# A change to a kernel

A Trainium2 kernel in raw Bass. Each change is traced through the code before it is run; then its result is given, and at the end why.

## The inputs

From the reference program:

~~~python
kernel_name = 'mk_hybrid_d1_jaxref_r8_485be2'
~~~

The reference program's inputs, by name, type and shape:

~~~text
L0_attn_a_x: float32 [16, 256, 128]
L0_attn_a_w_qkv: float32 [128, 384]
L0_attn_a_w_out: float32 [128, 128]
L0_attn_a_head_scales: float32 [8]
L0_attn_b_Wq: float32 [128, 128]
L0_attn_b_Wk: float32 [128, 128]
L0_attn_b_Wv: float32 [128, 128]
L0_ffn_Wr: float32 [8, 128]
L0_ffn_br: float32 [8]
L0_ffn_W1: float32 [8, 512, 128]
L0_ffn_b1: float32 [8, 512]
L0_ffn_W2: float32 [8, 128, 512]
L0_ffn_b2: float32 [8, 128]
L0_ffn_gamma: float32 [128]
L0_ffn_beta: float32 [128]
~~~

## The kernel

This version passes the check below. Parts that the changes do not touch are left out, as marked.

~~~python
from contextlib import ExitStack
import numpy as np
import concourse.bass as bass
from concourse import mybir
F32 = mybir.dt.float32
BF16 = mybir.dt.bfloat16
I32 = mybir.dt.int32
U32 = mybir.dt.uint32
ACT = mybir.ActivationFunctionType
ALU = mybir.AluOpType
AX = mybir.AxisListType
P = 128
# ... lines 13 to 36 left out
RAMP = 4
# ... lines 38 to 92 left out
class Waiting:
    def __init__(self, engine, semaphore):
        self.engine, self.semaphore = engine, semaphore
    def wait_ge(self, name, n, apart=False):
        if isinstance(n, At):
# ... lines 98 to 105 left out
def val(n):
    if not isinstance(n, At):
# ... lines 108 to 116 left out
def build(nc, x_in, w_a, w_o, wq_t, w_b, hs_in, wr, br, wall, gamma, beta, consts, counts, id_in, pads, out):
    with ExitStack() as ctx:
# ... lines 119 to 133 left out
        earlier = sb("earlier", [P, P], BF16)
# ... lines 135 to 271 left out
        def attention_steps(eng, li, step, tiles_done):
            early = 1 - li
            def one(s, m, on_):
                s = s + early
                def more(*turns):
                    if isinstance(s, int) and TAIL <= s < TAIL + len(turns):
                        tiles_done(turns[s - TAIL])
                step(s, m + early, [k + early for k in on_], more)
            steps(eng, STAGES_OF[li], one, RAMP if li else 0)
        def nothing(*turns):
            pass
        def settled(li, s):
            return li in SETTLED and (not isinstance(s, int) or SETTLED[li] <= s < TABLE_AT)
# ... lines 285 to 301 left out
        def pool_rstd(pool, which, pre, v, slot):
# ... lines 303 to 306 left out
            half = halfm[:, which, :] if isinstance(which, slice) else halfm[:, 0, :]
# ... lines 308 to 352 left out
        def both_norms(li, b, V, on_):
            which = ([CN] if COMBINE in on_ and li else []) + ([LN] if NORM in on_ else [])
            return which and slice(which[0], which[-1] + 1), V[0] - RAMP if li else V[1]
        def misc(li, name, n, rows=P, at=0):
            return pX[BANK[li][name]][0:rows, at:at + n]
        def act_attention(act, li, tiles_done, tiles=None):
# ... lines 359 to 362 left out
            def step(s, m, on_, more, gap=nothing):
                b, sl, V = names(li, s, m)
                if li and isinstance(s, int) and s == RAMP:
# ... lines 366 to 414 left out
                def norm():
                    if NORM in on_:
                        act.wait_ge("lnT_ps", V[1] - RING)
                        pre, v = ("n", V[1] - (RAMP - 1) * li)
                        if li and isinstance(s, int) and s < RAMP:
# ... lines 420 to 553 left out
        def sp_attention(sp, li, tiles_done, tiles=None):
# ... lines 555 to 558 left out
            def step(s, m, on_, more):
# ... lines 560 to 567 left out
                if STACK in on_:
# ... lines 569 to 571 left out
                    if isinstance(s, int) and s < STACK + RING:
# ... lines 573 to 582 left out
                if isinstance(s, int) and s == TABLE_AT + 1:
# ... lines 584 to 589 left out
                if PROJECT in on_:
                    i2 = sl[2]
                    sp.wait_ge("part3", V[2], apart=True)
                    if not isinstance(s, int) or b[2] >= RING:
# ... lines 594 to 610 left out
                step(2, 2, [COMBINE], nothing)
                step(3, 3, [COMBINE], nothing)
                step(3, 3, [PROJECT], nothing)
            attention_steps(sp, li, step, tiles_done)
        def idle_products(n, bank=pS[1]):
            for _ in range(n):
                nc.tensor.matmul(bank[:, :].rearrange("p (a w) -> p a w", a=4), identb[:, :],
                                 onesb[:, :].unsqueeze(1).to_broadcast([P, 4, P]), start=True, stop=True)
        def pe_attention(pe, li, tiles_done, tiles=None):
            L = LAYERS[li]
            H, hd, G, NB, R = L["H"], L["hd"], L["groups"], L["banks"], L["rows"]
            e0, g0, o0 = counts_of(li)
            OUT, RTE = OUTPUT[li], ROUTE[li]
            def mask(dst, m):
                nc.tensor.matmul(dst, identb[:, :], m, start=True, stop=False, skip_group_check=True)
            def step(s, m, on_, more, gap=nothing):
                if on_ == [SEND[li]]:
                    return
                def first_table():
                    if isinstance(s, int) and s == TABLE_AT:
                        pe.wait_ge("max_read", counts_of(li + 1)[0])
                        table(pe, li, 0, pM[0])
                b, sl, V = names(li, s, m)
                if li and isinstance(s, int) and s == RAMP:
                    pe.wait_ge("ones_set", 3)
                if li and isinstance(s, int) and s == RAMP + 1:
                    pe.wait_ge("ysum_sb", NJ)
                if li == 0 and isinstance(s, int) and s == MAXIMA:
                    pe.wait_ge("ones_set", 2)
                    pe.wait_ge("consts_made", 1)
                def count(k, back=0):
                    n = b[k] - back + (B * li + 1)
                    return min(n, B * (li + 1)) if isinstance(n, int) else n
                def start_idle(n):
                    if li == 0 and isinstance(s, int) and s < MAXIMA:
                        idle_products(n)
                def exp_bank(st, g, k):
                    if st not in on_:
                        return
                    c, heads = score_banks(L, g)[k]
                    pe.wait_ge("exp_done", e0 + (b[st] * G + g) * NB + k - 1)
                    if k == 0 and g == 0:
                        if isinstance(s, int) and st == EXPS and s == MAXIMA + B:
                            idle_products(7 - 2 * li, pM[1])
                        pe.wait_ge(f"m_in{sl[st]}", nth(b[st], sl[st], li) * 32)
                    dst = pS[(g * NB + k) % 2]
                    if c == "wide":
                        mask(dst[:, :].rearrange("p (a w) -> p a w", a=2)[:, :, 0:P], maske_n[:, 0:2, :])
                        kc, q0, w = 0, 0, T
                    elif c == "narrow":
                        mask(dst[:, :], maske_n[:, :, :].rearrange("p a q -> p (a q)"))
                        kc, q0, w = 1, P, P
                    else:
                        kc, q0, w = c, 0, T
                    for i, h in enumerate(heads):
                        mm = nc.tensor.matmul(dst[:, i * w:(i + 1) * w],
                                              kst[0:R + 2, sl[st], h, kc * P:(kc + 1) * P],
                                              qst[0:R + 2, sl[st], h, q0:q0 + w],
                                              start=not L["causal"], stop=True, skip_group_check=True)
                    mm.then_inc(s_("exp_ps"), 1)
                def max_bank(g, k):
                    if MAXIMA not in on_:
                        return
                    c, heads = score_banks(L, g)[k]
                    pe.wait_ge("max_read", e0 + (b[4] * G + g) * NB + k - 1)
                    if k == 0 and g == 0:
                        pe.wait_ge(f"st_in{sl[4]}", stacked(b[4], sl[4], li))
                    dst = pM[(g * NB + k) % 2]
                    if c == "wide":
                        mask(dst[:, :].rearrange("p (a w) -> p a w", a=2)[:, :, P:T], maskm_n[:, 0:2, :])
                        qc, w = 1, T
                    elif c == "narrow":
                        mask(dst[:, :], maskm_n[:, :, :].rearrange("p a q -> p (a q)"))
                        qc, w = 0, P
                    else:
                        qc, w = c, T
                    for i, h in enumerate(heads):
                        mm = nc.tensor.matmul(dst[:, i * w:(i + 1) * w], qst[0:R, sl[4], h, qc * P:(qc + 1) * P],
                                              kst[0:R, sl[4], h, 0:w],
                                              start=not L["causal"], stop=True, skip_group_check=True)
# ... lines 691 to 696 stand in the diff
                        exp_bank(EXPS, g - 1, k)
                def weigh(st, g, kc):
                    if st not in on_:
                        return
                    bank, half = (g, 0) if G == 2 else (g // 2, g % 2)
                    slot = 4 * g if G == 2 else half * 8 + bank * 4
                    if kc == 0:
                        pe.wait_ge("exp_done", e0 + (b[st] * G + g + 1) * NB)
                        if g == 0:
                            pe.wait_ge("v_sb", V[st])
                        if half == 0:
                            pe.wait_ge("o_sb", o0 + (b[st] - 1) * 2 + bank + 1)
                    for j in range(4):
                        at, src = 0, prob[:, g % 2]
                        if not L["causal"]:
                            rhs = src[:, 2 * kc + j // 2, (j % 2) * T:(j % 2 + 1) * T]
                        elif kc == 0:
                            rhs = src[:, j // 2, (j % 2) * T:(j % 2 + 1) * T]
                        else:
                            rhs, at = src[:, 2, j * P:(j + 1) * P], P
                        mm = nc.tensor.matmul(pO[bank][32 * j:32 * j + 32, at:T], vaug[:, sl[st], kc, slot + j, :], rhs,
                                              start=(kc == 0 and half == 0), stop=(kc == QC - 1 and half == G // 2 - 1),
                                              skip_group_check=True)
                    if kc == QC - 1:
                        mm.then_inc(s_("av_done"), 1)
                def transposes(name, src):
                    for c in range(QC):
                        tr = nc.tensor.transpose(misc(li, name, P, at=c * P), src(c), ident)
                    return tr
                def ln_columns():
                    pe.wait_ge("m_lo", count(EXPS))
                    if PROJECT in on_:
                        pe.wait_ge("ln_ready", V[2])
                        transposes("lnT", lambda c: ln[:, sl[2], c, :]).then_inc(s_("lnT_ps"), 1)
                        start_idle(1)
                def input_columns():
                    if li:
                        pe.wait_ge("v_sb", count(4))
                    else:
                        pe.wait_ge("lnT_sb", count(2))
                    if RTE in on_:
                        pe.wait_ge("t_ready", V[RTE])
                        transposes("tT", lambda c: row[:, sl[RTE], c, 0, 0:P]).then_inc(s_("tT_ps"), 1)
                def queries_keys():
                    if li:
                        pe.wait_ge("rank_read", count(RTE, 1))
                    else:
                        pe.wait_ge("on_done", count(OUT))
                    if PROJECT in on_:
                        pe.wait_ge("lnT_sb", V[2])
                        for a in range(2):
                            mm = nc.tensor.matmul(misc(li, "qk", 2 * T)[:, a * T:(a + 1) * T], wqkv[li][:, a, :],
                                                  lnT[:, sl[2], :], start=(a == 0), stop=False,
                                                  skip_group_check=True)
                        mm.then_inc(s_("qk_ps"), 1)
                        start_idle(2)
                def less(i):
                    if PROJECT in on_:
                        pe.wait_ge(f"part{i}", V[2])
                        nc.tensor.matmul(misc(li, "qk", 2 * T), minusb[:, :], parts[:, sl[2], :, i - 1, :],
                                         start=False, stop=True, skip_group_check=True).then_inc(s_(f"less{i}"), 1)
                        start_idle(2)
                def values():
                    if li:
                        pe.wait_ge("lnT_sb", count(2))
                    else:
                        pe.wait_ge("lg_done", count(RTE))
                    if MAXIMA in on_:
                        pe.wait_ge("lnT_sb", V[4])
                        for c in range(QC):
                            mm = nc.tensor.matmul(misc(li, "v", P, at=c * P), lnT[:, sl[4], c * P:(c + 1) * P],
                                                  wqkv[li][:, 2, :], start=True, stop=True)
                        mm.then_inc(s_("v_ps"), 1)
                def logits():
                    pe.wait_ge("tT_sb", count(RTE))
                    if RTE in on_:
                        pe.wait_ge("tT_sb", V[RTE])
                        for c in range(QC):
                            mm = nc.tensor.matmul(misc(li, "lg", E, at=c * E), tT[:, sl[RTE], c * P:(c + 1) * P],
                                                  wrs[:, :], start=True, stop=True)
# ... lines 777 to 803 left out
                def ranks():
                    if li:
                        if isinstance(s, int) and s == MAXIMA + B + 1:
                            idle_products(6, pM[1])
# ... lines 808 to 827 left out
                def results_product():
                    if OUT in on_:
                        if isinstance(s, int):
# ... lines 831 to 871 left out
                    weigh(LAST, 2, 0)
                    weigh(LAST, 2, 1)
                    max_bank(0, 2)
                    ln_columns()
                    exp_bank(LAST, 3, 2)
                    max_bank(0, 3)
                    exp_bank(LAST, 3, 3)
                    queries_keys()
                    values()
                    max_bank(1, 0)
                    max_bank(1, 1)
                    weigh(LAST, 3, 0)
                    weigh(LAST, 3, 1)
                    exp_bank(EXPS, 0, 0)
                    max_bank(1, 2)
                    exp_bank(EXPS, 0, 1)
                    max_bank(1, 3)
                    input_columns()
                    exp_bank(EXPS, 0, 2)
                    max_bank(2, 0)
                    less(1)
                    exp_bank(EXPS, 0, 3)
                    max_bank(2, 1)
                    logits()
                    max_bank(2, 2)
                    exp_bank(EXPS, 1, 0)
                    exp_bank(EXPS, 1, 1)
                    max_bank(2, 3)
                    less(2)
                    tokens_back(0)
                    max_bank(3, 0)
                    exp_bank(EXPS, 1, 2)
                    weigh(EXPS, 0, 0)
                    weigh(EXPS, 0, 1)
                    exp_bank(EXPS, 1, 3)
                    max_bank(3, 1)
                    tokens_back(1)
                    exp_bank(EXPS, 2, 0)
                    max_bank(3, 2)
                    exp_bank(EXPS, 2, 1)
                    weigh(EXPS, 1, 0)
                    weigh(EXPS, 1, 1)
                    max_bank(3, 3)
                    exp_bank(EXPS, 2, 2)
                    exp_bank(EXPS, 2, 3)
                    ranks()
                elif li == 0:
                    more(1, 1)
                    banks(0, 0)
                    tokens_back(None)
                    maxima_rows()
                    banks(0, 1)
                    weigh(LAST, 0, 0)
                    ln_columns()
                    banks(0, 2)
                    weigh(LAST, 0, 1)
                    max_bank(1, 0)
                    input_columns()
                    more(1, 1)
                    exp_bank(EXPS, 0, 0)
                    queries_keys()
                    weigh(LAST, 1, 0)
                    logits()
                    first_table()
                    more(1, 1)
                    banks(1, 1)
                    values()
                    less(1)
                    weigh(LAST, 1, 1)
                    results_columns()
                    more(1, 0)
                    banks(1, 2)
                    results_product()
                    less(2)
                    more(1, 0)
                    ranks()
                elif isinstance(s, int) and s == RAMP:
                    def two_banks(i):
                        for k in range(2 * i, 2 * i + 2):
                            max_bank(k // NB, k % NB)
                    step(3, 3, [PROJECT], nothing, two_banks)
                    for i in range(3, 6):
                        if i == 5:
                            idle_products(12)
                        two_banks(i)
                    ln_columns()
                    two_banks(6)
                    queries_keys()
                    values()
                    max_bank(3, 2)
                    less(1)
                    max_bank(3, 3)
                    less(2)
                    idle_products(8)
                    pe.wait_ge("part3", V[2])
                else:
                    more(2)
                    banks(0, 0)
                    maxima_rows()
                    banks(0, 1)
                    weigh(LAST, 2, 0)
                    banks(0, 2)
                    ln_columns()
                    gap(0)
                    banks(0, 3)
                    weigh(LAST, 2, 1)
                    max_bank(1, 0)
                    queries_keys()
                    gap(1)
                    exp_bank(EXPS, 0, 0)
                    banks(1, 1)
                    values()
                    weigh(LAST, 3, 0)
                    banks(1, 2)
                    less(1)
                    gap(2)
                    banks(1, 3)
                    input_columns()
                    more(1)
                    weigh(LAST, 3, 1)
                    banks(2, 0)
                    weigh(EXPS, 0, 0)
                    logits()
                    more(1)
                    banks(2, 1)
                    less(2)
                    first_table()
                    tokens_back(0)
                    banks(2, 2)
                    weigh(EXPS, 0, 1)
                    banks(2, 3)
                    banks(3, 0)
                    tokens_back(1)
                    banks(3, 1)
                    weigh(EXPS, 1, 0)
                    banks(3, 2)
                    banks(3, 3)
                    weigh(EXPS, 1, 1)
                    ranks()
            if li:
                tiles.upto(NJ - 4)
                tiles.first_half()
                step(2, 2, [PROJECT], nothing, lambda i: (tiles.second_half, tiles.first_half)[i % 2]())
                tiles.rest()
                idle_products(26)
            attention_steps(pe, li, step, tiles_done)
        def table(pe, li, part, bank):
            pe.wait_ge("chosen_made", 2 * li + part + 1)
            n = EARLY if part == 0 else REST
            for a, v, half in ((0, 0, 0), (1, 1, 0)) if part == 0 else \
                    ((0, 0, 0), (1, 1, 0), (2, 2, 0), (0, 3, 1), (1, 1, 1), (2, 2, 1)):
                mm = nc.tensor.matmul(bank[0:1, a * NJ:a * NJ + n], value[:, v:v + 1], chosen[:, half, 0:n],
                                      start=(a == 0 and half == 0), stop=True, skip_group_check=True)
            mm.then_inc(s_("table_ps"), 1)
        def dve_weights(dve):
            nc.vector.tensor_copy(identb[:, :], cst[:, 0, :])
            nc.vector.tensor_scalar(minusb[:, :], cst[:, 0, :], -1.0, None, ALU.mult)
            dve.wait_ge("proj_in", 16 * 2)
            dve.wait_ge("wq_ps", 1)
            nc.vector.tensor_copy(wqkv[0][:, 0, :], pX[0][:, 0:P])
            nc.vector.tensor_scalar(wqkv[1][:, 0, :], wqkv[1][:, 0, :], float(LAYERS[1]["hd"]) ** -0.5, None,
                                    ALU.mult).then_inc(s_("wq_made"), 1)
        def dve_constants():
            nc.vector.tensor_copy(earlier[:, :], cst[:, 3, :])
            nc.vector.tensor_copy(run[:, :], first_row)
            for a in range(4):
                nc.vector.tensor_copy(maskm_n[:, a, :], cst[:, 1, :])
                ins = nc.vector.tensor_copy(maske_n[:, a, :], cst[:, 2, :])
            ins.then_inc(s_("consts_made"), 1)
        def dve_attention(dve, li, tiles_done, tiles=None):
            L = LAYERS[li]
            H, hd, G, NB = L["H"], L["hd"], L["groups"], L["banks"]
            e0, _, _ = counts_of(li)
            OUT, RTE = OUTPUT[li], ROUTE[li]
# ... lines 1046 to 1060 left out
            def step(s, m, on_, more):
# ... lines 1062 to 1072 left out
                def norms(i):
# ... lines 1074 to 1077 left out
                    if i == -1 and NORM in on_:
                        if li:
                            dve.wait_ge("c_x", V[1] - B, apart=True)
                        else:
                            part = 1 + (b[1] > 0) + (b[1] >= FIRST) if isinstance(s, int) else 3
# ... lines 1083 to 1113 left out
                def choose(i):
# ... lines 1115 to 1117 left out
                    if i == 0:
                        if li == 0 and isinstance(s, int):
# ... lines 1120 to 1214 left out
                def first_table(make):
                    if isinstance(s, int) and s == TABLE_AT:
# ... lines 1217 to 1312 left out
                elif isinstance(s, int) and s == RAMP:
# ... lines 1314 to 1402 left out
        def pool_attention(pool, li, tiles_done, tiles=None):
# ... lines 1404 to 1407 left out
            def step(s, m, on_, more):
# ... lines 1409 to 1412 left out
                def number():
# ... lines 1414 to 1416 left out
                    if li == 0 and isinstance(s, int):
                        pool.wait_ge("weights_in", 16 * 6)
                    pool.wait_ge("index_done", V[SND])
                    if not isinstance(s, int) or b[SND]:
                        pool.wait_ge(f"scat{(slot - 1) % RING}", sent(b[SND] - 1, (slot - 1) % RING, li))
                    pool.wait_ge(f"t_cp{slot}", nth(b[SND], slot, li) * 16)
                    if li == 0 and isinstance(s, int):
# ... lines 1424 to 1449 left out
                if isinstance(s, int) and s >= TAIL:
# ... lines 1451 to 1644 left out
        def pe_experts(pe, li):
# ... lines 1646 to 1654 left out
            def hidden(j, k):
                if j == 0:
                    rows_in(0, 0)
                    idle_products(8)
# ... lines 1659 to 1895 left out
        def _(pe):
# ... lines 1897 to 1900 left out
            idle_products(5)
# ... lines 1902 to 2019 left out
~~~

## The check

Each version is built for the chip and then run in the instruction-level simulator with its race detector on. The run must end, and the outputs must be finite and agree with the reference within bounds. A version can fail by a data race, a semaphore race, a deadlock, NaN or inf, wrong values, a read of memory that it has not written, or a refusal by the build. The simulator fills memory that was never written with NaN and refuses most reads of bytes that still belong to an earlier tile.

## Change 1, to the kernel above

~~~diff
--- before.py
+++ after.py
@@ -691,6 +691,8 @@
                     mm.then_inc(s_("max_ps"), 1)
                 def banks(g, k):
                     max_bank(g, k)
+                    if li and isinstance(s, int) and s == RAMP + 1 and g < 2:
+                        idle_products(3)
                     if g == 0:
                         exp_bank(LAST, G - 1, k)
                     else:
~~~

### Trace

1. The diff has one hunk. Inside `banks(g, k)`, between `max_bank(g, k)` and the exp bank, it adds `idle_products(3)` when `li` is nonzero, `s == RAMP + 1` (5, from `RAMP = 4`) and `g < 2`. The call uses the default `bank=pS[1]`: three matmuls, 4 x 128 = 512 fp32 columns on 128 partitions, `start=True`. No semaphore, shape or tag is new.

2. Legality: `identb` is a 128x128 stationary operand and `onesb` is broadcast to [128, 4, 128]. The output fills exactly one 2 KiB bank. Both operands are written well before, because the same helper already runs in layer 1 (`idle_products(26)`, `idle_products(12)`). The operands close.

3. Which stages run at s = 5 with li = 1? `early = 1 - li` is 0. `max_bank` uses `b[4]`, so MAXIMA is 4. `exp_bank` names `st == EXPS and s == MAXIMA + B`; as the last EXPS step, that gives EXPS + B - 1 = MAXIMA + B, so EXPS is 5. At s = 5, MAXIMA therefore has b = 1, EXPS has b = 0, and LAST has not begun.

4. Which branch serves s = 5? The `elif li == 0` and `s == RAMP` branches do not. The first branch's condition is left out; its visible part looks like the settled schedule and calls no `banks`. The final `else` is the ramp schedule and does call it. At s = 5 LAST is still empty, which fits the `else`. The range in `SETTLED` is left out, so this remains an inference.

5. Layer 1 has G = 4 and NB = 4, since `two_banks` runs i = 0..7 over sixteen banks and `weigh` goes to group 3. The PE order in the `else` branch begins with `banks(0, 0)` to `banks(0, 3)`. Each issues a max bank into pM, then three idle matmuls into pS[1], then `exp_bank(LAST, 3, k)`, which returns at once. Could pS[1] still hold something live here? The preceding step's `idle_products(12)` and `idle_products(8)` wrote the same bank, and no score of this layer has been issued. These four trips do no harm on the printed lines.

6. `exp_bank(EXPS, 0, 0)` then waits for `exp_done >= e0 - 1` and writes pS[0]. `banks(1, 1)` does max bank (1,1), idle into pS[1], then `exp_bank(EXPS, 0, 1)`, whose index 1 % 2 selects pS[1]. The idle writes precede the score writes on the one engine. The Trainium skill's TensorEngine page says matmuls start and complete in program order, so the scores land last. This trip is also sound. `exp_ps` is incremented and the exp reader may now read pS[1].

7. `banks(1, 2)`: between the exp bank (0,1) and the new idle matmuls PE passes `values()` (waits on `lnT_sb`), `weigh(LAST, 3, 0)` (off), and `max_bank(1, 2)`, which waits `max_read >= e0 + (1*4 + 1)*4 + 2 - 1 = e0 + 21`. Does any of these say that pS[1] has been read? `max_read` counts reads of pM, and `lnT_sb` concerns the projection's columns. Neither is `exp_done`. The three idle matmuls then overwrite all 512 columns of pS[1].

8. Does the next exp bank's wait close it? `exp_bank(EXPS, 0, 2)` waits `exp_done >= e0 + 1`, but it comes after the idle matmuls and covers only bank 0, in pS[0]. Release of bank (0,1) needs `exp_done >= e0 + 2`, first demanded by `exp_bank(EXPS, 0, 3)`.

9. `banks(1, 3)`: `less(1)` waits on `part1`, then `max_bank(1, 3)` waits `max_read >= e0 + 22`, then idle writes pS[1] again. The last exp wait PE passed is still `e0 + 1`, so score bank (0,1) is unprotected a second time. Only an indirect chain through the left-out reader's order could protect it, and such a chain would have to come through `lnT_sb`, `part1` or `max_read`.

10. `banks(2, k)` and `banks(3, k)` fail `g < 2` and add nothing. The existing idle calls near live scores use `pM[1]` in `exp_bank` and `ranks`, each a bank chosen explicitly; here the default is the score bank in use.

11. The PSUM page of the Trainium skill counts a TensorEngine write against another engine's read of one bank and quadrant as a collision. If it lands before the read, the scores also become sums of ones. The values would be finite and wrong, but the unordered pair is met first. Semaphore counts are unchanged, so no hang follows. The forecast is a data race on pS[1] between the idle matmuls in `banks(1, 2)` and the exp read of bank (0,1). The remaining doubt is the unseen branch condition and any indirect ordering.

Verdict before the run: it fails with a data race (chance of passing: 6 in 100).

### Result

The version failed with a data race.

~~~text
PsumBankConflict: PSUM bank conflict (core 0): Activation READ(score1) and the earlier PE WRITE(score1) both use PSUM bank 1, partitions 0-31, and nothing orders them: the earlier instruction is PE instruction #2055 and engine Activation is only synchronized with PE instructions through #2048.
Prior Instruction I-10623 :  PE Matmult out=[dt.float32@score1_set:[[512, 128], [1, 512]]] in=[dt.bfloat16@onesb_set:[[128, 128], [0, 4], [1, 128]], dt.bfloat16@identb_set:[[128, 128], [1, 128]]] start_tensor_calc=True stop_tensor_calc=True tile_size=(128, 128) tile_position=(0, 0) 
Current Instruction I-15197 : ACT Activation wait:S[exp_ps]>=98 out=[dt.float32@prob_set+512:[[4096, 128], [1, 512]]] in=[dt.float32@score1_set:[[512, 128], [1, 512]], 0, 1, 0] func=ActivationFunctionType.Exp  update:S[exp_done]++1
~~~

## Trying a fix

Step 7 found it: `score1` is pS[1], `exp_ps`>=98 fits bank (0,1) if layer 0 counted 96, and the earlier PE write #2055 fits the last idle product of `banks(1, 2)`. Group 1 needs the next score's bank, after that bank's own `exp_done` wait.

~~~diff
--- before.py
+++ after.py
@@ -693,5 +693,7 @@
                     max_bank(g, k)
                     if li and isinstance(s, int) and s == RAMP + 1 and g < 2:
-                        idle_products(3)
+                        if g:
+                            pe.wait_ge("exp_done", e0 + (b[EXPS] * G + g - 1) * NB + k - 1)
+                        idle_products(3, pS[k % 2 if g else 1])
                     if g == 0:
                         exp_bank(LAST, G - 1, k)
~~~

For k = 1, 2, 3 the waits are e0, e0 + 1 and e0 + 2, which release pS[1], pS[0] and pS[1]. The next `exp_bank` makes the same wait and then overwrites that bank, so no new deadlock or count arises. All idle products stay. The group 0 products keep pS[1]; their safety against layer 0's last read rests on left-out ordering, the main remaining risk. Chance of passing: 90 in 100.

The patched version passed the check.

The run confirms that a wait for the bank's previous exp read, and `pS[0]` at `k` = 2, clear the reported conflict; the patched version was not run on a chip. The patch cures the fault. All idle products stay, but those of group 1 can no longer run ahead of that read. The waits for `k` = 1 and 3 were not tested alone, and group 0 still leans on left-out order.

## Why change 1 failed

Two rules decide: the check's demand that two engines on one PSUM bank be ordered, and the collision rule of the Trainium skill's PSUM page. Before the change, the `exp_done` wait inside `exp_bank` stood ahead of every score write, while `idle_products` carries no wait of its own.

A chip is exposed too (not run): overlap raises `PSUM_COLLISION`, and an earlier overwrite leaves ones in place of scores.

The trace in hindsight. The deciding steps were 7 and 8, and their waits recount correctly: `e0 + 21` and `e0 + 1`, with `e0 + 2` needed for release.

Step 11 is false in "the scores also become sums of ones": the product is identity by ones with `start=True`, so each value is overwritten with 1. Step 5 is false in "`two_banks` runs i = 0..7": the printed calls pass 3 to 6, the `gap` calls pass 0 to 2, and `max_bank(3, 2)` and `max_bank(3, 3)` issue the last two banks. The sixteen banks, and so G = 4 and NB = 4, still hold.

Step 4 rested on the left-out branch condition, and the result fits its choice of `else`. The indirect order that steps 9 and 11 left open is denied by "nothing orders them" for the reported pair. Step 9's second place, `banks(1, 3)`, keeps its idle products in `pS[1]` in the patched version, behind a wait for `e0 + 2`.

To carry over. When filler matmuls are added to a PE schedule, find which PSUM bank they write, whether the call or a default argument names it. Then check for each trip that the last access of that bank by another engine is ordered before them, by a wait of PE or a chain of waits; a wait for a reader of another bank serves only if that reader comes later on the same engine as that last access, or if such a chain runs through it.
